# A change to a kernel

A Trainium2 kernel in raw Bass. Each change is traced through the code before it is run; then its result is given, and at the end why.

## The inputs

From the reference program:

~~~python
kernel_name = 'mk_decoder_preln_d2_seqx_r8_73dbb5'
~~~

The reference program's inputs, by name, type and shape:

~~~text
x: float32 [16, 56, 256]
ctx_2048: float32 [16, 1500, 256]
mask_BxSx4224_bf0: bool [16, 56, 528]
L0_attn_W_qkv: float32 [8192, 256]
L0_attn_W_z: float32 [4096, 256]
L0_attn_W_b: float32 [32, 256]
L0_attn_W_a: float32 [32, 256]
L0_attn_conv_w: float32 [8192, 4]
L0_attn_dt_bias: float32 [32]
L0_attn_A_log: float32 [32]
L0_attn_norm_w: float32 [128]
L0_attn_W_out: float32 [256, 4096]
L0_xattn_wq: float32 [256, 256]
L0_xattn_wk: float32 [256, 256]
L0_xattn_wv: float32 [256, 256]
L0_xattn_wo: float32 [256, 256]
L0_ffn_gate_w: float32 [8, 256]
L0_ffn_w1: float32 [8, 512, 256]
L0_ffn_w2: float32 [8, 256, 512]
L0_ffn_w3: float32 [8, 512, 256]
L1_attn_Wq: float32 [256, 256]
L1_attn_bq: float32 [256]
L1_attn_Wk: float32 [128, 256]
L1_attn_bk: float32 [128]
L1_attn_Wv: float32 [128, 256]
L1_attn_bv: float32 [128]
L1_attn_Wo: float32 [256, 256]
L1_attn_bo: float32 [256]
L1_attn_rand_matrix: float32 [8, 16]
L1_xattn_Wq: float32 [256, 2048]
L1_xattn_Wk: float32 [256, 512]
L1_xattn_Wv: float32 [256, 512]
L1_xattn_Wo: float32 [2048, 256]
L1_xattn_q_norm_w: float32 [128]
L1_xattn_k_norm_w: float32 [128]
L1_ffn_W_r: float32 [8, 256]
L1_ffn_b_r: float32 [8]
L1_ffn_W1: float32 [1024, 256]
L1_ffn_b1: float32 [1024]
L1_ffn_W2: float32 [256, 1024]
L1_ffn_b2: float32 [256]
L1_ffn_A1: float32 [8, 8, 256]
L1_ffn_B1: float32 [8, 1024, 8]
L1_ffn_A2: float32 [8, 8, 1024]
L1_ffn_B2: float32 [8, 256, 8]
~~~

## The kernel

This version passes the check below. Parts that the changes do not touch are left out, as marked.

~~~python
from collections import namedtuple
from contextlib import ExitStack
import numpy as np
import concourse.bass as bass
from concourse import mybir
F32 = mybir.dt.float32
F32R = mybir.dt.float32r
ALU = mybir.AluOpType
ACT = mybir.ActivationFunctionType
AX = mybir.AxisListType
BATCH, SEQ, HID = 16, 56, 256
PAIRS = BATCH // 2
PT = 2 * SEQ
TOK = BATCH * SEQ
HALF = TOK // 2
HPAIRS = PAIRS // 2
CC = HID // 128
BANK = 512
SPLIT_TERMS = ((0, 0), (0, 1), (1, 0))
NK, DK, NV, KC = 16, 128, 32, 4
VPK = NV // NK
GROUPS = 4
GK = NK // GROUPS
GV = GK * VPK
SYS = PAIRS * GV
UNITS = PAIRS * GV // 4
BLK = SEQ // 2
CTX, KT = 1500, 125
NKT = CTX // KT
KS = 500
# ... lines 31 to 37 stand in the diff
AF = AD // 2
QKH = AH + AHKV
XH, XKV, XD = 16, 4, 128
XG = XH // XKV
GDN_BATCHES = 3
class Shared:
    pass
def sb(nc, ctx, name, shape, dt=F32):
    return ctx.enter_context(nc.sbuf_tensor(f"{name}_sb", list(shape), dt))
def pb(nc, ctx, name, banks):
    return ctx.enter_context(nc.psum_tensor(name, [128, banks, BANK], F32))
# ... lines 49 to 52 left out
def sems(nc, ctx, tag, names, pairs="", slots=""):
    ctx.callback(nc.all_engine_barrier)
    found = [sem(nc, ctx, f"{tag}_{n}") for n in names.split()]
    found += [[sem(nc, ctx, f"{tag}_{n}{j}") for j in range(2)] for n in pairs.split()]
    found += [[sem(nc, ctx, f"{tag}_{n}{j}") for j in range(ContextValues.SLOTS)] for n in slots.split()]
    return namedtuple("Semaphores", f"{names} {pairs} {slots}")(*found)
def load_constants(nc, k, t):
    with ExitStack() as ctx:
        s = sems(nc, ctx, "init", "loaded filled")
        block = ctx.enter_context(nc.Block())
        @block.sync
        def _(sp):
            sp.dma_start(k.x[:], t["x"].rearrange("(p q) d -> q p d", q=PT)).then_inc(s.loaded, 16)
            sp.dma_start(k.ident[:], t["ident"]).then_inc(s.loaded, 16)
            sp.wait_ge(s.loaded, 32)
        @block.gpsimd
        def _(pool):
            nc.gpsimd.memset(k.ones[:], 1.0).then_inc(s.filled, 1)
            nc.gpsimd.memset(k.minus_half[:], -0.5).then_inc(s.filled, 1)
            nc.gpsimd.memset(k.half[:], 0.5).then_inc(s.filled, 1)
            nc.gpsimd.memset(k.eps6[:], 1e-6).then_inc(s.filled, 1)
            pool.wait_ge(s.filled, 4)
def store_result(nc, k, out):
    with ExitStack() as ctx:
        s = sems(nc, ctx, "end", "stored")
        block = ctx.enter_context(nc.Block())
        @block.sync
        def _(sp):
            sp.dma_start(out.rearrange("(p q) d -> q p d", q=PT), k.x[:]).then_inc(s.stored, 16)
            sp.wait_ge(s.stored, 16)
def layernorm(nc, k, tag, loads, early=(), keep=None):
    with ExitStack() as ctx:
# ... lines 85 to 88 left out
        xn = keep if keep is not None else sb(nc, ctx, f"{tag}_xn", [PT, PAIRS, HID])
        ps = pb(nc, ctx, f"{tag}_ps", 4)
        s = sems(nc, ctx, tag, "loaded stats meanvar var_ready rstd_ready xn_ready turned copied")
        block = ctx.enter_context(nc.Block())
        @block.sync
        def _(sp):
            for dst, src in loads:
                sp.dma_start(dst, src).then_inc(s.loaded, 16)
            for dst, src, landed in early:
                sp.dma_start(dst, src).then_inc(landed, 16)
            sp.wait_ge(s.loaded, 16 * len(loads))
        @block.vector
        def _(dve):
# ... lines 102 to 112 left out
            for b in (1, 3):
                dve.wait_ge(s.turned, b + 1)
                nc.vector.tensor_copy(k.xnT[:, b % CC, (b // CC) * HALF:(b // CC + 1) * HALF],
                                      ps[:, b, 0:HALF]).then_inc(s.copied, 1)
        @block.gpsimd
        def _(pool):
            pool.wait_ge(s.var_ready, 1)
            nc.gpsimd.tensor_tensor(rstd[:], vareps[:], k.minus_half[0:PT, 0:PAIRS], ALU.pow)\
                .then_inc(s.rstd_ready, 1)
        @block.tensor
        def _(pe):
            for b in range(4):
                pe.wait_ge(s.xn_ready, HPAIRS * (b // CC + 1))
                for p in range(HPAIRS):
                    last = nc.tensor.transpose(ps[:, b, p * PT:(p + 1) * PT],
                                               xn[:, (b // CC) * HPAIRS + p, (b % CC) * 128:(b % CC + 1) * 128],
                                               k.ident[0:PT, 0:PT])
                last.then_inc(s.turned, 1)
        @block.scalar
        def _(act):
            for b in (0, 2):
                act.wait_ge(s.turned, b + 1)
                nc.scalar.copy(k.xnT[:, b % CC, (b // CC) * HALF:(b // CC + 1) * HALF],
                               ps[:, b, 0:HALF]).then_inc(s.copied, 1)
def overlap_view(tensor, base, count, width):
    first = tensor[:, base, 0:width]
    return bass.AP(tensor=first.tensor, offset=first.offset, ap=[list(first.ap[0]), [1, count], [1, width]])
def gdn_gates(nc, k, t):
    with ExitStack() as ctx:
        wba = sb(nc, ctx, "gg_wba", [128, CC, 2 * NV])
        rows = sb(nc, ctx, "gg_rows", [PT, 2 * NV])
# ... lines 144 to 154 left out
        ps = pb(nc, ctx, "gg_ps", 1)
        s = sems(nc, ctx, "gg", "product expb onep a_ready absa expa lna rate dt_ready done")
        block = ctx.enter_context(nc.Block())
        psv = ps[0:PT, 0, :].rearrange("q (p n) -> q p n", p=PAIRS)
        @block.tensor
        def _(pe):
            for p in range(PAIRS):
                for c in range(CC):
                    last = nc.tensor.matmul(psv[:, p, :], k.xnT[:, c, p * PT:(p + 1) * PT], wba[:, c, :],
                                            start=(c == 0), stop=(c == CC - 1))
            last.then_inc(s.product, 1)
        @block.scalar
        def _(act):
            act.wait_ge(s.product, 1)
            nc.scalar.activation(exp_b[:], psv[:, :, 0:NV], ACT.Exp, scale=-1.0).then_inc(s.expb, 1)
            nc.scalar.activation(rate[:], rows[:, NV:2 * NV], ACT.Exp).then_inc(s.rate, 1)
            act.wait_ge(s.absa, 1)
            nc.scalar.activation(exp_a[:], absa[:], ACT.Exp, scale=-1.0).then_inc(s.expa, 1)
            act.wait_ge(s.expa, 1)
            nc.scalar.activation(ln_a[:], exp_a[:], ACT.Ln, bias=1.0).then_inc(s.lna, 1)
# ... lines 175 to 206 left out
    block = ctx.enter_context(nc.Block())
# ... lines 208 to 214 left out
    def _(sp):
        for h in range(GK):
            if h >= 2:
                sp.wait_ge(s.conv_done, 4 * (grp * GK + h - 1))
            sp.dma_start(w[:, h % 2, :], t["gdn_w"][grp * GK + h]).then_inc(s.w_in[h % 2], 16)
# ... lines 220 to 352 left out
class ContextValues:
    SLOTS = 3
    def __init__(self, nc, k, t, s, ctx, tag, ps, batch, tiles_before):
        self.nc, self.k, self.t, self.s, self.ps = nc, k, t, s, ps
        self.batch, self.before = batch, tiles_before
# ... lines 358 to 362 left out
    def load(self, act, y):
        if y >= self.SLOTS:
            act.wait_ge(self.s.v_ps, self.before + 2 * (y - self.SLOTS + 1))
        src = self.t["c_ctxT"][self.batch + y // (NKT // 2)]
        lo = y % (NKT // 2) * 2 * KT
        act.dma_start(self.raw[:, y % self.SLOTS], src[:, :, lo:lo + 256]).then_inc(self.s.v_raw[y % self.SLOTS], 16)
# ... lines 369 to 392 left out
def gdn_systems_and_solve(nc, k, t, grp, s, ctx):
# ... lines 394 to 399 left out
    ps = pb(nc, ctx, "gv_ps", 4)
    ps_v = pb(nc, ctx, "gv_psv", 2)
    made = ContextValues(nc, k, t, s, ctx, "gv", ps_v, grp * GDN_BATCHES, grp * (GDN_BATCHES * NKT))
    block = ctx.enter_context(nc.Block())
    flat = lambda x: x.rearrange("m b r c -> m b (r c)")
# ... lines 405 to 412 left out
    def _(sp):
# ... lines 414 to 416 left out
        for part in range(4):
# ... lines 418 to 420 left out
            for half in range(2):
                for b in range(2):
                    r0 = half * SEQ + b * BLK
# ... lines 424 to 437 left out
        for half in range(2):
            for b in range(2):
                r0 = half * SEQ + b * BLK
# ... lines 441 to 549 left out
    ps = pb(nc, ctx, "go_ps", 8)
    Y, R, W, O, T, OUT = (0, 1), (2, 3), 4, 5, 6, 7
    block = ctx.enter_context(nc.Block())
# ... lines 553 to 559 left out
    def _(sp):
        sp.dma_start(wo[:], t["gdn_wo"][grp]).then_inc(s.wo_in, 16)
# ... lines 562 to 712 left out
        k.after = sb(nc, ctx, "after", [PT, PT])
# ... lines 714 to 749 left out
        ps = pb(nc, ctx, "cp_ps", 8)
        s = sems(nc, ctx, "cp", "product even odd padded")
        block = ctx.enter_context(nc.Block())
        @block.gpsimd
        def _(pool):
            nc.gpsimd.memset(k.qP[:, :, :, SEQ:], 0.0).then_inc(s.padded, 1)
            pool.wait_ge(s.padded, 1)
# ... lines 757 to 788 left out
        def _(act):
            for n in range(0, 16, 2):
                evacuate(act, n, nc.scalar.copy, nc.scalar.mul)
        @block.vector
        def _(dve):
            for n in range(1, 16, 2):
                evacuate(dve, n, nc.vector.tensor_copy, nc.vector.tensor_scalar_mul)
def context_softmax(nc, k, t):
    KEYS = CTX + SEQ
    SPAN = KEYS // 4
    NT = NKT + 1
    QT = 4
    LATER = PAIRS - 2
    with ExitStack() as ctx:
# ... lines 803 to 815 left out
        block = ctx.enter_context(nc.Block())
# ... lines 817 to 819 left out
        def _(sp):
            for p in range(2, PAIRS):
                loads = list(context_loads(k, t, p))
                sp.wait_ge(s.scored, p - 1)
                for dst, src, landed in loads[0:2]:
                    sp.dma_start(dst, src).then_inc(landed, 16)
                sp.wait_ge(s.pv, p - 1)
                for dst, src, landed in loads[2:4]:
                    sp.dma_start(dst, src).then_inc(landed, 16)
        @block.tensor
        def _(pe):
            def scores(p, spans):
# ... lines 832 to 834 left out
                for i in spans:
                    lo, hi = i * SPAN, min((i + 1) * SPAN, CTX)
# ... lines 837 to 898 left out
        def copy_probs(eng, copy, p, r, copied):
            tiles = range(r * QT, min(r * QT + QT, NT))
# ... lines 901 to 946 left out
def add_projection(nc, k, tag, w, srcT, chunks, bias=None):
    with ExitStack() as ctx:
        ps = pb(nc, ctx, f"{tag}_ps", 8)
        s = sems(nc, ctx, tag, "product biased added")
        block = ctx.enter_context(nc.Block())
        @block.tensor
        def _(pe):
            for p in range(PAIRS):
                for c in range(chunks):
                    last = nc.tensor.matmul(ps[0:PT, p, 0:HID], srcT[:, c, p * PT:(p + 1) * PT], w[:, c, :],
                                            start=(c == 0), stop=(c == chunks - 1))
                last.then_inc(s.product, 1)
        @block.vector
        def _(dve):
            if bias is not None:
                nc.vector.tensor_tensor(k.x[:], k.x[:], bias.unsqueeze(1).broadcast_to([PT, PAIRS, HID]),
                                        ALU.add).then_inc(s.biased, 1)
                dve.wait_ge(s.biased, 1)
            for p in range(PAIRS):
                dve.wait_ge(s.product, p + 1)
                nc.vector.tensor_tensor(k.x[:, p, :], k.x[:, p, :], ps[0:PT, p, 0:HID], ALU.add)\
                    .then_inc(s.added, 1)
def context_attention(nc, k, t):
    with ExitStack() as ctx:
# ... lines 971 to 976 left out
        k.ca = sems(nc, ctx, "ca", "", pairs="t_in n_in")
        context_projections(nc, k, t)
        context_softmax(nc, k, t)
def route(nc, k, tag, norm_tag, weight, bias, experts=8, loads=(), awaited=None,
          pool_work=None, act_work=None, keep=None):
    N = PAIRS * experts
    with ExitStack() as ctx:
# ... lines 984 to 995 left out
        before = sb(nc, ctx, f"{tag}_before", [PT, N, experts])
# ... lines 997 to 999 left out
        layernorm(nc, k, norm_tag, operands, keep=keep)
        ps = pb(nc, ctx, f"{tag}_ps", 1)
        s = sems(nc, ctx, tag, "product ex chain")
        block = ctx.enter_context(nc.Block())
# ... lines 1004 to 1007 left out
        def _(sp):
            for dst, src, loaded in loads:
                sp.dma_start(dst, src).then_inc(loaded, 16)
            if awaited is not None:
                sp.wait_ge(*awaited)
# ... lines 1013 to 1015 left out
        def _(pe):
            for p in range(PAIRS):
                for c in range(CC):
                    last = nc.tensor.matmul(ps[0:PT, 0, p * experts:(p + 1) * experts],
                                            k.xnT[:, c, p * PT:(p + 1) * PT], w[:, c, :],
                                            start=(c == 0), stop=(c == CC - 1))
            last.then_inc(s.product, 1)
        @block.scalar
        def _(act):
            if act_work is not None:
                act_work(act)
            act.wait_ge(s.chain, 3)
            nc.scalar.activation(ex[:], shifted[:], ACT.Exp).then_inc(s.ex, 1)
        @block.vector
        def _(dve):
            count = [0]
            def wait_all():
                dve.wait_ge(s.chain, count[0])
# ... lines 1034 to 1055 left out
            wait_all()
            step(nc.vector.tensor_tensor(cube(more), over_e(k.prob), over_j(k.prob), ALU.is_gt))
            step(nc.vector.tensor_tensor(cube(same), over_e(k.prob), over_j(k.prob), ALU.is_equal))
            wait_all()
            step(nc.vector.tensor_tensor(cube(tie), cube(same), earlier[:]
                                         .rearrange("q (e j) -> q e j", e=experts).unsqueeze(1)
                                         .broadcast_to([PT, PAIRS, experts, experts]), ALU.mult))
            wait_all()
# ... lines 1064 to 1073 stand in the diff
        over = sb(nc, ctx, "es_over", [128, E0, ECUTS])
        tiles = sb(nc, ctx, "es_tiles", [128, E0])
        before = sb(nc, ctx, "es_before", [128, E0, E0])
        first = sb(nc, ctx, "es_first", [128, E0])
        end = sb(nc, ctx, "es_end", [128, E0])
        place = sb(nc, ctx, "es_place", [PT, PAIRS, E0])
        chosen = sb(nc, ctx, "es_chosen", [PT, 2, PAIRS, E0])
        slotf = sb(nc, ctx, "es_slotf", [PT, 2, PAIRS])
        passed = sb(nc, ctx, "es_passed", [128, ETILES, E0])
        expert = sb(nc, ctx, "es_expert", [128, ETILES])
        rowf = sb(nc, ctx, "es_rowf", [128, ETILES])
        weighed = sb(nc, ctx, "es_weighed", [PT, 2, PAIRS, E0])
# ... lines 1086 to 1098 stand in the diff
            nc.tensor.matmul(count, plan[0:PT, 0:128], picked[:], start=True, stop=False)
            for p in range(PAIRS):
                last = nc.tensor.matmul(count[:, p + 1:, :], k.ones[0:PT, :],
# ... lines 1102 to 1107 stand in the diff
            def step(ins):
                ins.then_inc(s.planned, 1)
                done[0] += 1
            def settled():
                dve.wait_ge(s.planned, done[0])
            nc.vector.memset(picked[:, PAIRS, :], 0.0).then_inc(s.picked, 1)
            nc.vector.tensor_scalar(picked[:, 0:PAIRS, :], k.rank[:], 1.5, None, ALU.is_lt).then_inc(s.picked, 2)
            for m in range(2):
# ... lines 1116 to 1121 left out
            dve.wait_ge(s.counted, 1)
# ... lines 1123 to 1141 left out
            nc.vector.tensor_copy(k.slots[:], slotf[:]).then_inc(s.slots, 1)
# ... lines 1143 to 1148 left out
            settled()
            step(nc.vector.tensor_scalar(rowf[:], expert[:], float(E0 - 1), 128.0, ALU.min, ALU.mult))
            settled()
            nc.vector.tensor_scalar(k.rows[:], rowf[:], PART, None, ALU.add).then_inc(s.rows, 1)
            step(nc.vector.tensor_tensor(total[:], wraw[:, 0, :], wraw[:, 1, :], ALU.add))
            settled()
            step(nc.vector.reciprocal(rtotal[:], total[:]))
            settled()
# ... lines 1157 to 1262 stand in the diff
                    nc.vector.tensor_copy(flat(xT[:, i % 2]), pt[:, i % 2, 0:HID]).then_inc(s.xT, 1)
                i = n - 1
                if 0 <= i < ETILES:
                    dve.wait_ge(s.gated, i + 1)
                    dve.wait_ge(s.upped, 2 * i + 2)
                    if i >= 2:
                        dve.wait_ge(s.downed, i - 1)
                    nc.vector.tensor_tensor(flat(hid[:, i % 2]), gate[:, i % 2, :], up[:, i % 2 * 2 + 1, :],
# ... lines 1271 to 1296 stand in the diff
        k.prob = sb(nc, ctx, "rs_prob", [PT, PAIRS, E0])
        k.rank = sb(nc, ctx, "rs_rank", [PT, PAIRS, E0])
        k.wchoice = sb(nc, ctx, "rs_wchoice", [PT, 2, PAIRS])
# ... lines 1300 to 1317 stand in the diff
    PI = float(np.float32(np.pi))
    TWO_PI_HI = 6.28125
    TWO_PI_LO = 2 * np.pi - TWO_PI_HI
    with ExitStack() as ctx:
        w = sb(nc, ctx, "fp_w", [128, CC, 512])
        brow = sb(nc, ctx, "fp_brow", [PT, 512])
        cos = sb(nc, ctx, "fp_cos", [PT, AD])
# ... lines 1325 to 1341 left out
        ps = pb(nc, ctx, "fp_ps", 8)
        made = ContextValues(nc, k, t, k.fv, ctx, "fp", ps[:, 2:4], GROUPS * GDN_BATCHES, 0)
        s = sems(nc, ctx, "fp", "loaded product biased chain ssqm norm rnorm turned copied feat argued ready sined")
        block = ctx.enter_context(nc.Block())
        by_pair = lambda x, p: x[:, p * QKH:(p + 1) * QKH, :].rearrange("q h d -> q (h d)")
        @block.sync
        def _(sp):
            for dst, name in ((k.wo, "f_wo"), (k.bo, "f_bo")):
                sp.dma_start(dst[:], t[name]).then_inc(s.loaded, 16)
            made.load_weights(sp)
            sp.wait_ge(s.loaded, 32)
        @block.tensor
        def _(pe):
# ... lines 1355 to 1364 left out
            for turn in range(PAIRS + 1):
                if turn < PAIRS:
                    if turn >= 2:
                        pe.wait_ge(s.copied, turn - 1)
# ... lines 1369 to 1372 left out
                    last.then_inc(s.turned, 1)
# ... lines 1374 to 1376 left out
                pe.wait_ge(s.copied, p + 1)
# ... lines 1378 to 1384 left out
        def _(act):
# ... lines 1386 to 1391 left out
            for p in range(PAIRS):
                act.wait_ge(s.turned, p + 1)
                if p >= 2:
                    act.wait_ge(s.feat, p - 1)
                nc.scalar.copy(rotT[:, p % 2, :], ps[:, p % 2, 0:3 * PT]).then_inc(s.copied, 1)
# ... lines 1397 to 1400 left out
        def _(dve):
            count = [0]
            def step(ins):
                ins.then_inc(s.chain, 1)
                count[0] += 1
                dve.wait_ge(s.chain, count[0])
# ... lines 1407 to 1442 left out
def feature_mix(nc, k, t):
    QN, KN = AH * AD, AHKV * AD
    with ExitStack() as ctx:
# ... lines 1446 to 1450 left out
        ps = pb(nc, ctx, "fm_ps", 4)
        ps_v = pb(nc, ctx, "fm_psv", 2)
        FIRST = GROUPS * GDN_BATCHES + 1
        TILES = (BATCH - FIRST) * NKT
        made = ContextValues(nc, k, t, k.fv, ctx, "fm", ps_v, FIRST, NKT)
        s = sems(nc, ctx, "fm", "prod scored prod2 mixed out back turned copied")
        block = ctx.enter_context(nc.Block())
        @block.gpsimd
        def _(pool):
            for p in range(PAIRS):
                if p >= 2:
                    pool.wait_ge(s.scored, p - 1)
                feat = k.feat[:, p * QKH:(p + 1) * QKH, :]
                nc.gpsimd.tensor_tensor(prod[:, p % 2], feat[:, 0:AH, :].unsqueeze(2)
                                        .broadcast_to([PT, AH, AHKV, AD]),
                                        feat[:, AH:, :].unsqueeze(1).broadcast_to([PT, AH, AHKV, AD]),
                                        ALU.mult).then_inc(s.prod, 1)
# ... lines 1468 to 1480 left out
        def _(sp):
            made.load_weights(sp)
            for p in range(PAIRS):
                sp.wait_ge(s.mixed, p + 1)
                for e in range(2):
                    sp.dma_start(k.scratch_f[2 * p + e].rearrange("h t d -> t h d"),
                                 mixed[e * SEQ:(e + 1) * SEQ, p]).then_inc(s.out, 16)
            sp.wait_ge(s.out, 16 * BATCH)
            flat = k.scratch_f.rearrange("b h t d -> (b h t d)").rearrange("(p q n) -> q p n", q=PT, n=HID)
            sp.dma_start(again[:], flat).then_inc(s.back, 16)
# ... lines 1491 to 1503 left out
        def _(act):
            for y in range(made.SLOTS):
                made.load(act, y)
            for x in range(TILES):
                made.evict(act, x, TILES)
            made.finish(act, TILES)
            for b in range(4):
                act.wait_ge(s.turned, b + 1)
                nc.scalar.mul(k.oT[:, b % CC, (b // CC) * HALF:(b // CC + 1) * HALF], ps[:, b, 0:HALF],
                              2.0 / AD).then_inc(s.copied, 1)
def feature_attention(nc, k, t):
    with ExitStack() as ctx:
# ... lines 1516 to 1520 left out
        k.scratch_f = nc.dram_tensor("scratch_f", [BATCH, AH, SEQ, AD], F32, kind="Internal").ap()
# ... lines 1522 to 1532 left out
def grouped_queries(nc, k, t, pre):
    QUADS = PAIRS * XKV
    with ExitStack() as ctx:
# ... lines 1536 to 1546 left out
        ps = pb(nc, ctx, "gq_ps", 4)
        pt = pb(nc, ctx, "gq_pt", 2)
        s = sems(nc, ctx, "gq", "product squared ssq mean rms normed turned weight copied")
        out = [sem(nc, ctx, f"gq_out{j}") for j in range(2)]
        block = ctx.enter_context(nc.Block())
        quad = lambda x: x.rearrange("q (v n) -> q v n", v=4)
        @block.sync
        def _(sp):
            sp.dma_start(k.raw[:], t["x_ctxT"][0]).then_inc(pre.raw_in, 16)
            sp.dma_start(wraw[:], t["x_wk"]).then_inc(pre.w_in, 16)
            sp.wait_ge(pre.split, 2)
            sp.dma_start(k.raw[:], t["x_ctxT"][1]).then_inc(pre.raw_in, 16)
            for p in range(PAIRS):
                sp.wait_ge(s.copied, XKV * (p + 1))
                sp.dma_start(k.scratch_q[p], qT[:, p % 2]).then_inc(out[p % 2], 16)
            for j in range(2):
                sp.wait_ge(out[j], 16 * (PAIRS // 2))
# ... lines 1564 to 1584 left out
        def _(act):
            act.wait_ge(s.weight, 1)
            for u in range(QUADS + 2):
# ... lines 1588 to 1596 left out
                if v >= 0:
                    p, g = v // XKV, v % XKV
                    act.wait_ge(s.turned, v + 1)
                    if p >= 2:
                        act.wait_ge(out[p % 2], 16 * (p // 2))
                    nc.scalar.mul(qT[:, p % 2, :, g * 4:(g + 1) * 4, :].rearrange("d j h n -> d h j n"),
                                  pt[:, v % 2, 0:4 * PT].rearrange("d (h j n) -> d h j n", h=4, j=2), nws[:]).then_inc(s.copied, 1)
# ... lines 1604 to 1615 left out
        def _(dve):
            nc.vector.scalar_tensor_tensor(out=nws[:], in0=nw[:, 0:1], scalar=float(XD) ** -0.5, in1=nw[:, 1:2],
                                           op0=ALU.mult, op1=ALU.mult).then_inc(s.weight, 1)
            for u in range(QUADS):
# ... lines 1620 to 1632 left out
                if u >= 2:
                    dve.wait_ge(s.turned, u - 1)
# ... lines 1635 to 1637 left out
def grouped_softmax(nc, k, t, pre):
    HP = XH // 2
    TILES = [2, 2, 2, 2, 2, 2, 0, 0]
    FIRST = [sum(TILES[:h]) for h in range(HP + 1)]
    QT = 4
    PV = 2 * QT
    PIECES = NKT // QT
    ROUNDS = NKT // QT
    with ExitStack() as ctx:
# ... lines 1647 to 1668 left out
        s = sems(nc, ctx, "gx", "scored negmax exped rtotal probn pv stored projected added "
                 "k_ps k_sq k_ssq k_mean k_rms k_normed wo_in q_in q_high q_split k_high k_low", pairs="val_in")
        turned = [sem(nc, ctx, f"gx_turned{j}") for j in range(2)]
        copied = [sem(nc, ctx, f"gx_copied{j}") for j in range(2)]
        block = ctx.enter_context(nc.Block())
# ... lines 1674 to 1676 left out
        def plan(first, last):
            tasks, n = [], 0
            def turn(kind, e, x):
                nonlocal n
                tasks.append((kind, e, x, n % 2, n // 2))
                n += 1
# ... lines 1683 to 1686 left out
            for e in range(2 * HP):
                j, h = e // HP % 2, e % HP
                making = not (last and j == 1)
                made = list(range(FIRST[h - 1], FIRST[h])) if making and h else []
                tiles = list(range(FIRST[h], FIRST[h + 1])) if making else []
# ... lines 1692 to 1700 left out
                for tile in made:
                    if tile % QT == QT - 1 and not (last and tile // QT > 0):
                        tasks.append(("split", e, tile // QT, None, None))
                if e % 2 and (e > 1 or not first):
                    tasks.append(("late_values", e - 3, 0, 0, copies))
                if old:
                    turn("turn_probs", e - 1, ROUNDS - 1)
                tasks.append(("norm", e, 0, None, None))
                if h % 2 and not (last and j == 1 and h == HP - 1):
                    tasks.append(("low_keys", e, (h // 2 + 1) % XKV, None, None))
                if h == 0 and not (last and j == 1):
# ... lines 1712 to 1722 stand in the diff
                    tasks.append(("high_keys", e, (h // 2 + 1) % XKV, None, so_far()))
                if e == 1 and not first:
                    tasks.append(("project", -1, 0, None, None))
            return tasks
        def ending():
            tasks = [("turn_probs", -1, r, r % 2, r // 2) for r in range(ROUNDS)]
            uses = ((ROUNDS + 1) // 2, ROUNDS // 2)
            return tasks + [("early_values", -2, 0, (ROUNDS - 1) % 2, uses),
                            ("late_values", -2, 0, (ROUNDS - 1) % 2, uses), ("project", -1, 0, None, None)]
        def pairs(eng, task):
# ... lines 1733 to 1754 left out
        def _(sp):
            def load(n):
                sp.wait_ge(pre.split, 2 * n)
                sp.dma_start(k.raw[:], t["x_ctxT"][n]).then_inc(pre.raw_in, 16)
# ... lines 1759 to 1791 left out
        def _(pe):
            def make_keys(slot, count, tile, pieces, fresh=False):
                if tile % QT == 0:
                    pe.wait_ge(pre.split, 2 * pieces)
                if not fresh:
                    pe.wait_ge(s.k_normed, count - 1)
                lo = tile % QT * KT
# ... lines 1799 to 1803 left out
            def turn_keys(tile, count, bank, use):
                pe.wait_ge(s.k_normed, count + 1)
                pe.wait_ge(copied[bank], use)
# ... lines 1807 to 1809 left out
                last.then_inc(turned[bank], 1)
            def task(i, kind, e, n, bank, use):
# ... lines 1812 to 1825 left out
                elif kind == "turn_keys":
                    slot, count = key_tile(i, e, n)
                    turn_keys(n, count, bank, use)
                elif kind == "make_keys":
                    slot, count = key_tile(i, e, n)
                    pn = PIECES * (j + 1) + n // QT
                    make_keys(pn % 2, count, n, 2 * PIECES * i + pn + 1)
                elif kind == "turn_probs":
                    if n == 0:
                        pe.wait_ge(s.probn, step + 1)
                    pe.wait_ge(copied[bank], use)
# ... lines 1837 to 2009 left out
def lora_slots(nc, k, a1):
    ER = E1 * R1
    with ExitStack() as ctx:
        chosen = sb(nc, ctx, "ls_chosen", [PT, 2, PAIRS, E1])
        z = sb(nc, ctx, "ls_z", [PT, 2, PAIRS, 128])
        ps = pb(nc, ctx, "ls_ps", 1)
        pt = pb(nc, ctx, "ls_pt", 4)
        s = sems(nc, ctx, "ls", "product onehot chosen weight scaled zeroed masked turned copied low summed")
        block = ctx.enter_context(nc.Block())
        psv = ps[0:PT, 0, :].rearrange("q (p n) -> q p n", p=PAIRS)
        @block.gpsimd
        def _(pool):
            nc.gpsimd.memset(z[:], 0.0).then_inc(s.zeroed, 1)
# ... lines 2023 to 2037 left out
        def _(act):
            for n in range(4):
                act.wait_ge(s.turned, n + 1)
                nc.scalar.copy(k.zs[:, 0, n // 2, (n % 2) * HALF:(n % 2 + 1) * HALF], pt[:, n, 0:HALF])\
                    .then_inc(s.copied, 1)
# ... lines 2043 to 2069 left out
def lora_mlp(nc, k, w1s, b1xs, b1, w2a2, b2x, b2):
    FT = F1 // 128
    ER = E1 * R1
    with ExitStack() as ctx:
# ... lines 2074 to 2077 left out
        up = pb(nc, ctx, "lm_up", 4)
        down = pb(nc, ctx, "lm_down", 2)
        pt = pb(nc, ctx, "lm_pt", 2)
        s = sems(nc, ctx, "lm", "upped differed based changed first_gelued gelued downed weighed parted zeroed summed turned copied last added")
        block = ctx.enter_context(nc.Block())
# ... lines 2083 to 2086 left out
        def _(pool):
            nc.gpsimd.memset(z2[:], 0.0).then_inc(s.zeroed, 1)
# ... lines 2089 to 2147 left out
        def _(dve):
# ... lines 2149 to 2163 left out
            for n in range(2 * PAIRS):
                p, m = n // 2, n % 2
                dve.wait_ge(s.downed, n + 1)
# ... lines 2167 to 2180 left out
            for p in range(PAIRS):
                dve.wait_ge(s.last, p + 1)
                nc.vector.tensor_tensor(k.x[:, p, :], k.x[:, p, :], up[0:PT, p % 4, 0:HID], ALU.add)\
                    .then_inc(s.added, 1)
def routed_lora(nc, k, t):
    with ExitStack() as ctx:
# ... lines 2187 to 2195 left out
        ER, FT = E1 * R1, F1 // 128
# ... lines 2197 to 2205 left out
        s = sems(nc, ctx, "rl", "loaded high low")
# ... lines 2207 to 2209 left out
        def high_parts(act):
            for parts, src in to_split:
                if src is w1:
                    act.wait_ge(s.loaded, 16 * len(operands))
                nc.scalar.copy(parts[:, 0], src[:]).then_inc(s.high, 1)
# ... lines 2215 to 2219 left out
        route(nc, k, "r1", "ln5", t["r1_w"], t["r1_b"], loads=[(dst[:], t[name], s.loaded) for dst, name in operands],
              awaited=(s.loaded, 16 * len(operands)), pool_work=low_parts,
              act_work=high_parts)
# ... lines 2223 to 2229 left out
        k.ident = sb(nc, ctx, "ident", [128, 128])
# ... lines 2231 to 2241 left out
def lay_out(**inputs):
# ... lines 2243 to 2246 left out
    def rows(v, n):
# ... lines 2248 to 2253 left out
    for h in range(NK):
        r0 = [qd + h * DK, h * DK, 2 * qd + 2 * h * DK, 2 * qd + (2 * h + 1) * DK]
# ... lines 2256 to 2274 left out
    nat[:, 0:KT] = a["ctx_2048"].reshape(BATCH, NKT, KT, HID).transpose(0, 2, 1, 3)
    o["c_ctx"] = nat
    for n in "qkvo":
        o[f"c_w{n}"] = chunked(a[f"L0_xattn_w{n}"])
    o["r0_w"] = chunked(a["L0_ffn_gate_w"])
    e = np.arange(E0)
    o["earlier"] = rows((e[None, :] < e[:, None]).astype(np.float32).reshape(-1), PT)
    w1, w2, w3 = a["L0_ffn_w1"], a["L0_ffn_w2"], a["L0_ffn_w3"]
# ... lines 2283 to 2291 stand in the diff
    o["f_b"] = rows(np.concatenate([a["L1_attn_bq"], a["L1_attn_bk"], a["L1_attn_bv"]]), PT)
    o["f_wo"] = chunked(a["L1_attn_Wo"])
    o["f_bo"] = rows(a["L1_attn_bo"], PT)
    inv = (1.0 / np.float32(10000.0) ** (np.arange(0, AD, 2, dtype=np.float32) / AD)).astype(np.float32)
    ang = np.arange(SEQ, dtype=np.float32)[:, None] * inv[None, :]
    ang = np.concatenate([ang, ang], axis=1)
    sign = np.where(np.arange(AD) < AF, -1.0, 1.0).astype(np.float32)
# ... lines 2299 to 2332 left out
~~~

## The check

Each version is built for the chip and then run in the instruction-level simulator with its race detector on. The run must end, and the outputs must be finite and agree with the reference within bounds. A version can fail by a data race, a semaphore race, a deadlock, NaN or inf, wrong values, a read of memory that it has not written, or a refusal by the build. The simulator fills memory that was never written with NaN and refuses most reads of bytes that still belong to an earlier tile.

## Change 1, to the kernel above

~~~diff
--- before.py
+++ after.py
@@ -31,7 +31,7 @@
 NKS = CTX // KS
 E0, F0 = 8, 512
 ECUTS = TOK // 128
-ETILES, WSLOTS = 2 * ECUTS + E0 - 1, 4
+ETILES, WSLOTS, EROW = 2 * ECUTS + E0 - 1, 4, HID + 4
 E1, R1, F1 = 8, 8, 1024
 LSCALE = 2.0
 AH, AHKV, AD = 16, 8, 16
@@ -1064,10 +1064,12 @@
             step(nc.vector.tensor_tensor(before[:], more[:], tie[:], ALU.add))
             wait_all()
             step(nc.vector.tensor_reduce(k.rank[:].rearrange("q p e -> q (p e)"), before[:], AX.X, ALU.add))
-def expert_slots(nc, k, t, s, plan):
+def routed_experts(nc, k, t, s, plan):
     CUTS, AT = plan[:, 128:128 + ECUTS], plan[:, 128 + ECUTS:128 + ECUTS + ETILES]
     EARLIER = plan[:, 128 + ECUTS + ETILES:128 + ECUTS + ETILES + E0 * E0]
-    PART = plan[:, 128 + ECUTS + ETILES + E0 * E0:]
+    PART = plan[:, 128 + ECUTS + ETILES + E0 * E0:128 + ECUTS + ETILES + E0 * E0 + 1]
+    FT = F0 // 128
+    W13 = CC * F0
     with ExitStack() as ctx:
         picked = sb(nc, ctx, "es_picked", [PT, PAIRS + 1, E0])
         onehot = sb(nc, ctx, "es_onehot", [PT, 2, PAIRS, E0])
@@ -1086,13 +1088,43 @@
         wraw = sb(nc, ctx, "es_wraw", [PT, 2, PAIRS])
         total = sb(nc, ctx, "es_total", [PT, PAIRS])
         rtotal = sb(nc, ctx, "es_rtotal", [PT, PAIRS])
-        ps = pb(nc, ctx, "es_ps", 1)
-        count = ps[:, 0, 0:(PAIRS + 1) * E0].rearrange("q (p e) -> q p e", e=E0)
+        xr = sb(nc, ctx, "et_xr", [128, ETILES, EROW])
+        xT = sb(nc, ctx, "et_xT", [128, 2, CC, 128])
+        gate = sb(nc, ctx, "et_gate", [128, 2, FT * 128])
+        hid = sb(nc, ctx, "et_hid", [128, 2, FT, 128])
+        home = sb(nc, ctx, "et_home", [128, ETILES], mybir.dt.uint32)
+        res = sb(nc, ctx, "et_res", [128, 3, HID])
+        got = sb(nc, ctx, "et_got", [PT, 2, PAIRS, HID])
+        up = pb(nc, ctx, "et_up", 4)
+        pt = pb(nc, ctx, "et_pt", 2)
+        down = pb(nc, ctx, "et_down", 2)
+        count = pt[:, 0, 0:(PAIRS + 1) * E0].rearrange("q (p e) -> q p e", e=E0)
         w_in = (s.w_in0, s.w_in1, s.w_in2, s.w_in3)
+        x_in = (s.x_in0, s.x_in1, s.x_in2, s.x_in3)
+        got_in = (s.got0, s.got1, s.got2, s.got3)
+        res_out = (s.res_out0, s.res_out1, s.res_out2)
         block = ctx.enter_context(nc.Block())
+        w13 = [[k.we[:, j, m * W13:(m + 1) * W13].rearrange("c (k n) -> c k n", k=CC) for m in range(2)]
+               for j in range(WSLOTS)]
+        w2 = [k.we[:, j, 2 * W13:].rearrange("c (k n) -> c k n", k=FT) for j in range(WSLOTS)]
+        flat = lambda x: x.rearrange("q f n -> q (f n)")
+        GROUPS_X = (0, 3, 9, 15, ETILES)
+        def group_of(i):
+            return sum(i >= g for g in GROUPS_X[1:])
         @block.sync
         def _(sp):
-            sp.wait_ge(s.cleared, 16)
+            sp.wait_ge(s.scattered, 32 * PAIRS)
+            for g in range(4):
+                lo, hi = GROUPS_X[g], GROUPS_X[g + 1]
+                sp.dma_start(xr[:, lo:hi, :], k.slot_rows[lo * 128:hi * 128].rearrange("(i q) d -> q i d", q=128))\
+                    .then_inc(x_in[g], 16)
+            for j in range(3):
+                sp.wait_ge(res_out[j], 16 * (ETILES // 3))
+            rows = k.result_rows[0:2 * TOK].rearrange("(m p q) d -> m p q d", m=2, q=PT)
+            for g in range(4):
+                for m in range(2):
+                    sp.dma_start(got[:, m, 2 * g:2 * g + 2, :], rows[m, 2 * g:2 * g + 2].rearrange("p q d -> q p d"))\
+                        .then_inc(got_in[g], 16)
         @block.tensor
         def _(pe):
             pe.wait_ge(s.picked, 3)
@@ -1102,6 +1134,53 @@
                                         picked[:, p, :].unsqueeze(1).broadcast_to([PT, PAIRS - p, E0]),
                                         start=False, stop=(p == PAIRS - 1))
             last.then_inc(s.counted, 1)
+            for n in range(ETILES + 2):
+                i = n
+                if i < ETILES:
+                    pe.wait_ge(x_in[group_of(i)], 16)
+                    if i >= 2:
+                        pe.wait_ge(s.xT, i - 1)
+                    for c in range(CC):
+                        last = nc.tensor.transpose(pt[:, i % 2, c * 128:(c + 1) * 128],
+                                                   xr[:, i, c * 128:(c + 1) * 128], k.ident[:])
+                    last.then_inc(s.turned, 1)
+                i = n - 1
+                if 0 <= i < ETILES:
+                    pe.wait_ge(s.xT, i + 1)
+                    pe.wait_ge(w_in[i % WSLOTS], 16 * (i // WSLOTS) + 16)
+                    if i >= 2:
+                        pe.wait_ge(s.hidden, i - 1)
+                    for m in range(2):
+                        for f in range(FT):
+                            for c in range(CC):
+                                last = nc.tensor.matmul(up[:, i % 2 * 2 + m, f * 128:(f + 1) * 128],
+                                                        w13[i % WSLOTS][m][:, c, f * 128:(f + 1) * 128],
+                                                        xT[:, i % 2, c, :], start=(c == 0), stop=(c == CC - 1))
+                        last.then_inc(s.upped, 1)
+                i = n - 2
+                if 0 <= i < ETILES:
+                    pe.wait_ge(s.hidden, i + 1)
+                    if i >= 2:
+                        pe.wait_ge(s.evicted, i - 1)
+                    for f in range(FT):
+                        last = nc.tensor.matmul(down[:, i % 2, 0:HID], hid[:, i % 2, f, :], w2[i % WSLOTS][:, f, :],
+                                                start=(f == 0), stop=(f == FT - 1))
+                    last.then_inc(s.downed, 1)
+        @block.scalar
+        def _(act):
+            for n in range(ETILES + 1):
+                i = n
+                if i < ETILES:
+                    act.wait_ge(s.upped, 2 * i + 1)
+                    if i >= 2:
+                        act.wait_ge(s.hidden, i - 1)
+                    nc.scalar.activation(gate[:, i % 2, :], up[:, i % 2 * 2, :], ACT.Silu).then_inc(s.gated, 1)
+                i = n - 1
+                if 0 <= i < ETILES:
+                    act.wait_ge(s.downed, i + 1)
+                    if i >= 3:
+                        act.wait_ge(res_out[i % 3], 16 * (i // 3))
+                    nc.scalar.copy(res[:, i % 3, :], down[:, i % 2, 0:HID]).then_inc(s.evicted, 1)
         @block.vector
         def _(dve):
             done = [0]
@@ -1157,106 +1236,11 @@
             step(nc.vector.tensor_tensor(k.wchoice[:], wraw[:], rtotal[:].unsqueeze(1)
                                          .broadcast_to([PT, 2, PAIRS]), ALU.mult))
             settled()
-        @block.gpsimd
-        def _(pool):
-            pool.wait_ge(s.cleared, 16)
-            pool.wait_ge(s.slots, 1)
-            for m in range(2):
-                for p in range(PAIRS):
-                    nc.gpsimd.indirect_dma_start(k.slot_rows, bass.IndirectOffsetOnAxis(k.slots[:, m, p:p + 1], 0),
-                                                 k.xn[:, p, :], None).then_inc(s.scattered, 16)
-            pool.wait_ge(s.rows, 1)
-            for i in range(WSLOTS):
-                nc.gpsimd.indirect_dma_start(k.we[:, i, :], None, t["s_w"],
-                                             bass.IndirectOffsetOnAxis(k.rows[:, i:i + 1], 0)).then_inc(w_in[i], 16)
-            pool.wait_ge(s.scattered, 32 * PAIRS)
-def expert_tiles(nc, k, t, s):
-    FT = F0 // 128
-    W13 = CC * F0
-    with ExitStack() as ctx:
-        xr = sb(nc, ctx, "et_xr", [128, 3, HID])
-        xT = sb(nc, ctx, "et_xT", [128, 2, CC, 128])
-        gate = sb(nc, ctx, "et_gate", [128, 2, FT * 128])
-        hid = sb(nc, ctx, "et_hid", [128, 2, FT, 128])
-        res = sb(nc, ctx, "et_res", [128, 2, HID])
-        got = sb(nc, ctx, "et_got", [PT, PAIRS, 2, HID])
-        up = pb(nc, ctx, "et_up", 4)
-        pt = pb(nc, ctx, "et_pt", 2)
-        down = pb(nc, ctx, "et_down", 2)
-        w_in, x_in = (s.w_in0, s.w_in1, s.w_in2, s.w_in3), (s.x_in0, s.x_in1, s.x_in2)
-        got_in = (s.got0, s.got1, s.got2, s.got3, s.got4, s.got5, s.got6, s.got7)
-        block = ctx.enter_context(nc.Block())
-        w13 = [[k.we[:, j, m * W13:(m + 1) * W13].rearrange("c (k n) -> c k n", k=CC) for m in range(2)]
-               for j in range(WSLOTS)]
-        w2 = [k.we[:, j, 2 * W13:].rearrange("c (k n) -> c k n", k=FT) for j in range(WSLOTS)]
-        flat = lambda x: x.rearrange("q f n -> q (f n)")
-        @block.sync
-        def _(sp):
-            def load(i):
-                if i >= 3:
-                    sp.wait_ge(s.turned, i - 2)
-                sp.dma_start(xr[:, i % 3, :], k.slot_rows[i * 128:(i + 1) * 128]).then_inc(x_in[i % 3], 16)
-            for i in range(3):
-                load(i)
-            for i in range(ETILES):
-                if i + 3 < ETILES:
-                    load(i + 3)
-                sp.wait_ge(s.evicted, i + 1)
-                sp.dma_start(k.result_rows[i * 128:(i + 1) * 128], res[:, i % 2, :]).then_inc(s.res_out[i % 2], 16)
-        @block.tensor
-        def _(pe):
-            for n in range(ETILES + 2):
-                i = n
-                if i < ETILES:
-                    pe.wait_ge(x_in[i % 3], 16 * (i // 3) + 16)
-                    if i >= 2:
-                        pe.wait_ge(s.xT, i - 1)
-                    for c in range(CC):
-                        last = nc.tensor.transpose(pt[:, i % 2, c * 128:(c + 1) * 128],
-                                                   xr[:, i % 3, c * 128:(c + 1) * 128], k.ident[:])
-                    last.then_inc(s.turned, 1)
-                i = n - 1
-                if 0 <= i < ETILES:
-                    pe.wait_ge(s.xT, i + 1)
-                    pe.wait_ge(w_in[i % WSLOTS], 16 * (i // WSLOTS) + 16)
-                    if i >= 2:
-                        pe.wait_ge(s.hidden, i - 1)
-                    for m in range(2):
-                        for f in range(FT):
-                            for c in range(CC):
-                                last = nc.tensor.matmul(up[:, i % 2 * 2 + m, f * 128:(f + 1) * 128],
-                                                        w13[i % WSLOTS][m][:, c, f * 128:(f + 1) * 128],
-                                                        xT[:, i % 2, c, :], start=(c == 0), stop=(c == CC - 1))
-                        last.then_inc(s.upped, 1)
-                i = n - 2
-                if 0 <= i < ETILES:
-                    pe.wait_ge(s.hidden, i + 1)
-                    if i >= 2:
-                        pe.wait_ge(s.evicted, i - 1)
-                    for f in range(FT):
-                        last = nc.tensor.matmul(down[:, i % 2, 0:HID], hid[:, i % 2, f, :], w2[i % WSLOTS][:, f, :],
-                                                start=(f == 0), stop=(f == FT - 1))
-                    last.then_inc(s.downed, 1)
-        @block.scalar
-        def _(act):
             for n in range(ETILES + 1):
                 i = n
                 if i < ETILES:
-                    act.wait_ge(s.upped, 2 * i + 1)
-                    if i >= 2:
-                        act.wait_ge(s.hidden, i - 1)
-                    nc.scalar.activation(gate[:, i % 2, :], up[:, i % 2 * 2, :], ACT.Silu).then_inc(s.gated, 1)
-                i = n - 1
-                if 0 <= i < ETILES:
-                    act.wait_ge(s.downed, i + 1)
-                    if i >= 2:
-                        act.wait_ge(s.res_out[i % 2], 16 * (i // 2))
-                    nc.scalar.copy(res[:, i % 2, :], down[:, i % 2, 0:HID]).then_inc(s.evicted, 1)
-        @block.vector
-        def _(dve):
-            for n in range(ETILES + 1):
-                i = n
-                if i < ETILES:
+                    dve.wait_ge(x_in[group_of(i)], 16)
+                    nc.vector.tensor_copy(home[:, i:i + 1], xr[:, i, HID:HID + 1]).then_inc(s.home, 1)
                     dve.wait_ge(s.turned, i + 1)
                     if i >= 2:
                         dve.wait_ge(s.upped, 2 * (i - 1))
@@ -1271,26 +1255,39 @@
                                             ALU.mult).then_inc(s.hidden, 1)
             for p in range(PAIRS):
                 for m in range(2):
-                    dve.wait_ge(got_in[p], 32)
+                    dve.wait_ge(got_in[p // 2], 32)
                     if m:
                         dve.wait_ge(s.added, 2 * p + 1)
-                    nc.vector.scalar_tensor_tensor(out=k.x[:, p, :], in0=got[:, p, m, :],
+                    nc.vector.scalar_tensor_tensor(out=k.x[:, p, :], in0=got[:, m, p, :],
                                                    scalar=k.wchoice[:, m, p:p + 1], in1=k.x[:, p, :],
                                                    op0=ALU.mult, op1=ALU.add).then_inc(s.added, 1)
         @block.gpsimd
         def _(pool):
-            for i in range(WSLOTS, ETILES):
-                pool.wait_ge(s.downed, i - WSLOTS + 1)
+            def weights(i):
                 nc.gpsimd.indirect_dma_start(k.we[:, i % WSLOTS, :], None, t["s_w"],
                                              bass.IndirectOffsetOnAxis(k.rows[:, i:i + 1], 0))\
                     .then_inc(w_in[i % WSLOTS], 16)
-            for j in range(2):
-                pool.wait_ge(s.res_out[j], 16 * ((ETILES + 1 - j) // 2))
-            for p in range(PAIRS):
-                for m in range(2):
-                    nc.gpsimd.indirect_dma_start(got[:, p, m, :], None, k.result_rows,
-                                                 bass.IndirectOffsetOnAxis(k.slots[:, m, p:p + 1], 0))\
-                        .then_inc(got_in[p], 16)
+            pool.wait_ge(s.cleared, 16)
+            pool.wait_ge(s.slots, 1)
+            for n in range(2 * PAIRS):
+                m, p = n // PAIRS, n % PAIRS
+                nc.gpsimd.indirect_dma_start(k.slot_rows, bass.IndirectOffsetOnAxis(k.slots[:, m, p:p + 1], 0),
+                                             k.xn[:, m, p, :], None).then_inc(s.scattered, 16)
+                if n == 6:
+                    pool.wait_ge(s.rows, 1)
+                    weights(0)
+                if n == 10:
+                    weights(1)
+            for i in range(2, WSLOTS):
+                weights(i)
+            for i in range(ETILES):
+                if i + WSLOTS < ETILES:
+                    pool.wait_ge(s.downed, i + 1)
+                    weights(i + WSLOTS)
+                pool.wait_ge(s.evicted, i + 1)
+                pool.wait_ge(s.home, i + 1)
+                nc.gpsimd.indirect_dma_start(k.result_rows, bass.IndirectOffsetOnAxis(home[:, i:i + 1], 0),
+                                             res[:, i % 3, :], None).then_inc(res_out[i % 3], 16)
 def routed_swiglu(nc, k, t):
     with ExitStack() as ctx:
         k.t = t
@@ -1300,18 +1297,23 @@
         k.slots = sb(nc, ctx, "rs_slots", [PT, 2, PAIRS], mybir.dt.uint32)
         k.rows = sb(nc, ctx, "rs_rows", [128, ETILES], mybir.dt.uint32)
         plan = sb(nc, ctx, "rs_plan", [128, t["s_plan"].shape[1]])
-        k.xn = sb(nc, ctx, "rs_xn", [PT, PAIRS, HID])
+        k.xn = sb(nc, ctx, "rs_xn", [PT, 2, PAIRS, EROW])
         k.we = sb(nc, ctx, "rs_we", [128, WSLOTS, 2 * CC * F0 + F0 // 128 * HID])
-        k.slot_rows = nc.dram_tensor("slot_rows", [ETILES * 128, HID], F32, kind="Internal").ap()
-        k.result_rows = nc.dram_tensor("result_rows", [ETILES * 128, HID], F32, kind="Internal").ap()
-        s = sems(nc, ctx, "rs", "cleared plan_in picked counted planned slots rows scattered turned xT upped gated hidden "
-                 "downed evicted added w_in0 w_in1 w_in2 w_in3 x_in0 x_in1 x_in2 "
-                 "got0 got1 got2 got3 got4 got5 got6 got7", pairs="res_out")
-        route(nc, k, "r0", "ln2", t["r0_w"], None, keep=k.xn,
+        k.slot_rows = nc.dram_tensor("slot_rows", [ETILES * 128, EROW], F32, kind="Internal").ap()
+        k.result_rows = nc.dram_tensor("result_rows", [2 * TOK + 128, HID], F32, kind="Internal").ap()
+        s = sems(nc, ctx, "rs", "cleared plan_in copied picked counted planned slots rows scattered home turned xT upped gated "
+                 "hidden downed evicted added w_in0 w_in1 w_in2 w_in3 x_in0 x_in1 x_in2 x_in3 got0 got1 got2 got3 "
+                 "res_out0 res_out1 res_out2")
+        ids = plan[0:PT, t["s_plan"].shape[1] - 2 * PAIRS:].rearrange("q (m p) -> q m p", m=2)
+        def second_copy(act):
+            nc.scalar.copy(k.xn[:, 1, :, 0:HID], k.xn[:, 0, :, 0:HID]).then_inc(s.copied, 1)
+            act.wait_ge(s.plan_in, 16)
+            nc.scalar.copy(k.xn[:, :, :, HID], ids).then_inc(s.copied, 1)
+            act.wait_ge(s.copied, 2)
+        route(nc, k, "r0", "ln2", t["r0_w"], None, keep=k.xn[:, 0, :, 0:HID], act_work=second_copy,
               loads=[(plan[:], t["s_plan"], s.plan_in), (k.slot_rows, t["s_empty"], s.cleared)],
               awaited=(s.plan_in, 16))
-        expert_slots(nc, k, t, s, plan)
-        expert_tiles(nc, k, t, s)
+        routed_experts(nc, k, t, s, plan)
 def feature_products(nc, k, t):
     NH = PAIRS * QKH
     MAGIC = 1.5 * 2.0 ** 23
@@ -1712,11 +1714,12 @@
                     tasks.append(("halve_queries", e, 0, None, None))
                 if e % 2 == 0 and old:
                     tasks.append(("early_values", e - 2, 0, (n - 1) % 2, so_far()))
-                for tile in made:
-                    turn("turn_keys", e, tile)
-                for tile in tiles:
-                    tasks.append(("make_keys", e, tile, None, None))
-                    tasks.append(("square_keys", e, tile, None, None))
+                for x in range(max(len(made), len(tiles))):
+                    if x < len(tiles):
+                        tasks.append(("make_keys", e, tiles[x], None, None))
+                        tasks.append(("square_keys", e, tiles[x], None, None))
+                    if x < len(made):
+                        turn("turn_keys", e, made[x])
                 for tile in tiles:
                     tasks.append(("sum_keys", e, tile, None, None))
                 if h % 2 == 0 and not (last and j == 1 and h == HP - 2):
@@ -2283,9 +2286,12 @@
     row = np.concatenate([128.0 * np.arange(ECUTS), np.arange(ETILES) + 0.5, (e[None, :] < e[:, None]).reshape(-1)])
     after = np.zeros((128, 128))
     after[0:PT, 0:PT] = np.arange(PT)[:, None] < np.arange(PT)[None, :]
-    o["s_plan"] = f(np.concatenate([after, np.broadcast_to(row, (128, row.size)), np.arange(128)[:, None]],
+    o["s_plan"] = f(np.concatenate([after, np.broadcast_to(row, (128, row.size)), np.arange(128)[:, None],
+                                    np.arange(2 * PAIRS)[None, :] * PT + np.arange(128)[:, None]],
                                    axis=1).astype(np.float32))
-    o["s_empty"] = np.zeros((ETILES * 128, HID), np.float32)
+    empty = np.zeros((ETILES * 128, EROW), np.float32)
+    empty[:, HID] = 2 * TOK + np.arange(ETILES * 128) % 128
+    o["s_empty"] = empty
     o["s_w"] = f(np.concatenate([np.concatenate([chunked(w1[i]).reshape(128, -1), chunked(w3[i]).reshape(128, -1),
                                            chunked(w2[i]).reshape(128, -1)], axis=1) for i in range(E0)]))
     o["f_w"] = chunked(np.concatenate([a["L1_attn_Wq"], a["L1_attn_Wk"], a["L1_attn_Wv"]]))
~~~

### Trace

1. Hunks in order.
   - Constants: `EROW` = 260.
   - `expert_slots` and `expert_tiles` merge into `routed_experts`. `PART` is cut to one column. `xr` becomes [128,21,260], `res` three slots, `got` [PT,2,PAIRS,HID], and `home` is new. PSUM is `up` 4, `pt` 2 and `down` 2 banks, with `count` moved into `pt` bank 0.
   - SP loads `xr` in four groups and reads results densely.
   - PE and ACT loops move into the planning block. DVE gains the `home` copy. Pool scatters input rows, gathers weights and scatters results.
   - `routed_swiglu`: `k.xn` is [PT,2,PAIRS,260], `result_rows` has 1920 rows, and `second_copy` runs on ACT in `route`.
   - `grouped_softmax`: `turn_keys` is interleaved with make and square.
   - Host: `s_plan` gains 16 columns, and `s_empty` gains a home column.

2. Shapes. ECUTS = 896/128 = 7 and ETILES = 21. The plan width is 128+7+21+64+1+16 = 237. `PART` takes column 220 and `ids` takes 221 to 236, viewed as (m p). The id is (m*8+p)*112+q, at most 1791 for q below 112. `result_rows[0:1792]` is viewed "(m p q)" with q = 112, the same formula. An empty slot row holds 1792 + row%128, at most 1919, inside 1920 rows. The indices fit, and fp32 holds them exactly.

3. Who writes `k.xn`? Layernorm fills `[:,0,:,0:256]` through `keep` in an earlier block. `second_copy` writes `[:,1,:,0:256]`, waits `plan_in` 16, writes column 256 for both m, then waits `copied` 2. The block end comes before the scatters. The SP queue in `route` issues the plan load before its own wait, so the ACT wait is met. Whether an omitted layernorm line needs a contiguous `xn` is not printed.

4. Are columns 257 to 259 of `k.xn` written? No printed line does so. The scatter source `k.xn[:, m, p, :]` moves all 260, and the group load carries them into `xr`. PE reads only `xr[..., c*128:(c+1)*128]`, at most column 255, and DVE reads `HID:HID+1`. The twelve bytes reach no arithmetic and no output. They are nevertheless transferred unwritten under this name, so a check on DMA sources could object. This remains a risk, not a demonstrated wrong value.

5. Does tile 0's transpose into `pt` bank 0 overrun `count`? The transpose waits `x_in[0]` 16. SP loads only after `scattered` >= 256. Each of the 16 scatters follows `s.slots` 1, which DVE raises on `k.slots`, computed from the counts. The slot calculation needs every expert's totals, so its count reads precede it. Lines 1123-1141, where `count` is read, are left out; nothing printed after the slots copy reads it. Bank total 4+2+2 = 8.

6. `x_in` groups are 0-2, 3-8, 9-14 and 15-20. `group_of(0)`=0, `group_of(3)`=1, `group_of(9)`=2, `group_of(20)`=3. Each semaphore receives one DMA of 16 and is waited at 16. PE and DVE both wait before reading. `scattered` has sixteen DMAs in flight, but its only wait is the full 256, which no partial set satisfies.

7. Weight slots: `weights(0..3)` fill slots 0 to 3. `weights(4)` waits `downed` 1, when tile 0's last matmul has read slot 0. The middle, i=10: `weights(14)` waits `downed` 11, and PE waits `w_in[2]` at 16*3+16 = 64 for tile 14. The last, i=16, issues `weights(20)`. One load is in flight per slot semaphore. Pool waits `rows` 1 before the first gather, and DVE raises it without needing Pool.

8. Could the merged loops deadlock? Pool at i=0 waits `downed` 1, `evicted` 1 and `home` 1; tile 0 needs only weights 0 and group 0. ACT's eviction of tile 3 waits `res_out[0]` 16, the scatter of tile 0, already issued at trip 0. DVE raises `home` before its `turned` wait. For tile 4, PE needs `weights(4)`, issued in Pool's first trip. At the end, tile 20 waits `res_out[2]` at 16*6 = 96: tiles 2,5,8,11,14,17, six of them. No cycle.

9. `res` slot reuse: slot i%3 is overwritten after scatter i-3 has landed, with one scatter in flight per semaphore. SP waits each at 16*7 = 112, all 21 scatters, before reading `result_rows`. `got_in[g]` gets two DMAs, and DVE waits 32, the full sum. `home` is uint32 written by DVE from fp32, and Pool waits `home` i+1 before using column i.

10. Do result scatters overlap in DRAM? Real rows have unique homes. Dummy rows are unique within a tile, because row%128 is its partition, so the repeated-index warning of the Trainium skill's DMA page is not met inside one DMA. Across tiles, 2688-1792 = 896 empty slots share 128 rows. Scatter i is ordered after i-3 only; i-1 and i-2 may be in flight. The same page says one queue gives no write order. Two empty tiles therefore make unordered writes to dummy rows. SP reads only rows 0 to 1791, so no value depends on them. A detector resolving actual rows and ignoring queue position could report it. The before version kept sixteen scatters on `k.slot_rows` unordered, but at distinct rows, so whole-destination tracking would already have objected there. The risk stays open.

11. The end of the block leaves nothing in flight: PE waits every `w_in`, SP waits `scattered` and `res_out`, and DVE waits `got_in`. The removed SP wait on `cleared` is covered, since Pool waits it before scattering. The final DVE update uses `got[:, m, p]` with matching `wchoice[:, m, p]`, and `added` orders m=1 after m=0.

12. `grouped_softmax`: at h=1 the list was turn 0, turn 1, make 2, square 2, make 3, square 3; now make 2, square 2, turn 0, make 3, square 3, turn 1. `make_keys` waits `k_normed` >= count-1, so make 3 needs two tiles normalized, tiles 0 and 1, by the `scale_keys` tasks earlier in this step's list. `turn_keys` waits count+1, met by the same `scale_keys` tasks. Turn numbering increments only inside `turn`, so bank and use remain in sequence. `sum_keys` still follows all turns. The square and sum bodies are left out.

13. Large SBUF items: `we` 49,152, `xr` 21,840, `xn` 16,640, `got` 16,384 and about 13 KiB of `xT`, `gate`, `hid` and `res`. With `k.x` and `k.xnT` the visible sum is near 135 KiB, clear of 208 KiB.

14. The arithmetic path, waits and slot counts hold. The riskiest new access whose result matters is SP's dense read of `result_rows`, closed by the three `res_out` waits at 112. Two doubts remain: overlapping dummy writes, first among possible faults, and three unwritten columns carried by DMA. Neither reaches an output, so a pass is moderately favoured.

Verdict before the run: it passes the check (chance of passing: 60 in 100).

### Result

The version read memory that it had not written, or went out of bounds.

~~~text
RuntimeError: Attempt to read data for sbuf tensor rs_xn_sb (id: 97) accessed memory that's potentially conflicting with
  - ca_qP_sb (line 46, 
~~~

## Trying a fix

Step 4 found this: `rs_xn_sb` is `k.xn`, whose columns 257 to 259 the scatters read unwritten. Those bytes still belong to the earlier `ca_qP_sb`; line 46 is likely its allocation, and the message is cut there. Dropping the three unused columns mends every copy of the row.

~~~diff
--- before.py
+++ after.py
@@ -32,5 +32,5 @@
 E0, F0 = 8, 512
 ECUTS = TOK // 128
-ETILES, WSLOTS, EROW = 2 * ECUTS + E0 - 1, 4, HID + 4
+ETILES, WSLOTS, EROW = 2 * ECUTS + E0 - 1, 4, HID + 1
 E1, R1, F1 = 8, 8, 1024
 LSCALE = 2.0
~~~

With `EROW` = 257, layernorm and `second_copy` write every column that the scatters read, and `k.xn`, `slot_rows`, `xr` and `s_empty` shrink together. Index 256 stays the home column. Rows become 1028 bytes, still whole fp32 elements, and the SBUF total falls. The main remaining risk is step 10's unordered writes to the dummy rows of `result_rows`, which the first message may have hidden. A pass is favoured. Chance of passing: 76 in 100.

The patched version failed with a data race.

~~~text
RaceCondition: Single-core race (core 0)
WRITE(result_rows) without proper synchronization with prior op WRITE(result_rows) that updates rs_res_out1 to 16, but this WRITE only waited on rs_res_out1 >= 0 since its last clear or decrement (64 increments before that are not counted). Both are SDMA packets (numbered per (queue, engine) ring, over the whole run, in the order their producers registered them): prior is packet #23 on SWDGE queue 0 (qPoolDynamic) engine 10; current is packet #27 on SWDGE queue 0 (qPoolDynamic) engine 10: same ring (engine 10), but no packet from #23 up to (not including) #27 carries DMB or WB, and a bit on th [cut]
[cut]
~~~

### A second try, on top of the first

The run shows that the first fault is gone and that another one, hidden by it, now shows. Both writes named are to `result_rows`. The prior one raises `rs_res_out1` to 16, so it is tile 1's scatter; the current one waited for no count of that semaphore and shares ring 10 as packet 27 after packet 23. Likely it is tile 2's or 3's. Tile 3 waits only `res_out[0]`, through the eviction, and ring order does not order two writes. The changed line `empty[:, HID] = 2 * TOK + np.arange(ETILES * 128) % 128` sends the empty slots of every tile to the same 128 rows. Step 10 left this risk open. The repair can be distinct targets or a wait per scatter; a dummy row per slot keeps three scatters in flight. The message is cut after the ring text.

~~~diff
--- before.py
+++ after.py
@@ -1301,5 +1301,5 @@
         k.we = sb(nc, ctx, "rs_we", [128, WSLOTS, 2 * CC * F0 + F0 // 128 * HID])
         k.slot_rows = nc.dram_tensor("slot_rows", [ETILES * 128, EROW], F32, kind="Internal").ap()
-        k.result_rows = nc.dram_tensor("result_rows", [2 * TOK + 128, HID], F32, kind="Internal").ap()
+        k.result_rows = nc.dram_tensor("result_rows", [2 * TOK + ETILES * 128, HID], F32, kind="Internal").ap()
         s = sems(nc, ctx, "rs", "cleared plan_in copied picked counted planned slots rows scattered home turned xT upped gated "
                  "hidden downed evicted added w_in0 w_in1 w_in2 w_in3 x_in0 x_in1 x_in2 x_in3 got0 got1 got2 got3 "
@@ -2291,5 +2291,5 @@
                                    axis=1).astype(np.float32))
     empty = np.zeros((ETILES * 128, EROW), np.float32)
-    empty[:, HID] = 2 * TOK + np.arange(ETILES * 128) % 128
+    empty[:, HID] = 2 * TOK + np.arange(ETILES * 128)
     o["s_empty"] = empty
     o["s_w"] = f(np.concatenate([np.concatenate([chunked(w1[i]).reshape(128, -1), chunked(w3[i]).reshape(128, -1),
~~~

Empty slots now name rows 1792 to 4479, one each, inside 4480 rows; real slots keep rows 0 to 1791. All 21 scatters are then disjoint, and fp32 holds every index exactly. SP still reads only the real rows after all three counts of 112. Only DRAM grows. The risk is a detector that compares whole destinations, yet the 16 unordered scatters to distinct rows of `slot_rows` have raised no report, so a pass is favoured. Chance of passing: 84 in 100.

The patched version passed the check.

The run confirms that nothing else in the change is refused; the patched version was not run on a chip. The patches cure both faults and add no wait, so scatters of different tiles may still be in flight together. The 260-column row is given up, and `result_rows` grows from 1920 to 4480 rows. The passing run has both patches, so the second was not tested alone. Whether tile 2 or 3 made the reported write stays a guess.

## Why change 1 failed

The first rule is the check's own: it refuses most reads of bytes that still belong to an earlier tile, and the read of a DMA source is one of those refused. Before the change, `k.xn` had rows of `HID` columns, all filled by layernorm, and no padding for a scatter to carry.

The second rule is that a queue does not order one write after an earlier write, so writes in flight together need distinct bytes or a wait. The Trainium skill's DMA page leaves a kernel only the completion semaphore for that. Before the change each tile's result went to its own block, `k.result_rows[i * 128:(i + 1) * 128]`.

By the code, a chip would carry stale bytes into `k.slot_rows` and `xr`, and would leave the dummy rows in an unknown order. PE uses columns 0 to 255, DVE column 256, and SP reads rows 0 to 1791 of `result_rows`. No result depends on either fault.

The trace in hindsight. The forecast was wrong. Step 4 found the first fault, then asked whether the bytes reach arithmetic or an output and called them "a risk". The check refuses the read itself. `EROW = HID + 4`, the two copies in `second_copy` and the scatter source together showed a certain failure on every schedule.

Step 10 found the second fault, and the second run reported it. "The risk stays open" was too mild: two writes to one row with no order between them are a race in this check, whether or not the row is read. Its distinction between distinct and shared rows held: the scatters to `k.slot_rows` drew no report. Step 14 let the absence of an effect on outputs favour a pass for both.

Step 8's "tile 0 needs only weights 0 and group 0" is false for the count that Pool waits for: PE runs tile 1's up matmuls before tile 0's down matmuls, so `downed` 1 also needs `weights(1)`. That gather is issued before Pool's loop, so the conclusion that there is no cycle stands.

Step 13's "near 135 KiB" is loose. The items listed, with `k.x` and `k.xnT`, add to 132,688 bytes, about 129.6 KiB; the conclusion on space stands.

To carry over. When a change pads a tensor's row, compare the columns written with the full width that each DMA reads. Under this check an unwritten source column fails even when nothing later uses it. Rows that only absorb dummy writes need the same care: give each write in flight its own row, or order the writes.
